# A change to a kernel

A Trainium2 kernel in raw Bass. Each change is traced through the code before it is run; then its result is given, and at the end why.

## The inputs

From the reference program:

~~~python
kernel_name = 'mk_decoder_preln_d1_seqx_r8_3a9c43'
~~~

The reference program's inputs, by name, type and shape:

~~~text
x: float32 [16, 128, 256]
ctx_2048: float32 [16, 128, 256]
L0_attn_Wq: float32 [256, 256]
L0_attn_Wk: float32 [256, 64]
L0_attn_Wv: float32 [256, 64]
L0_attn_Wo: float32 [256, 256]
L0_attn_head_scales: float32 [8]
L0_xattn_time_decay: float32 [256]
L0_xattn_time_first: float32 [256]
L0_ffn_w_gate: float32 [1024, 256]
L0_ffn_w_up: float32 [1024, 256]
L0_ffn_w_down: float32 [256, 1024]
~~~

## The kernel

This version passes the check below. Parts that the changes do not touch are left out, as marked.

~~~python
from contextlib import ExitStack
import numpy as np
import concourse.bass as bass
from concourse import mybir
F32 = mybir.dt.float32
F32R = mybir.dt.float32r
BF16 = mybir.dt.bfloat16
ALU = mybir.AluOpType
ACT = mybir.ActivationFunctionType
AX = mybir.AxisListType
P = 128
NB = 16
C = 256
KC = C // P
H, KVH, DH = 8, 2, 32
REP = H // KVH
# ... lines 17 to 22 left out
LN_EPS = 1e-5
# ... lines 24 to 27 left out
NP = NB // 2
TOK = 2 * P
T1 = P + 1
# ... lines 31 to 33 left out
def need(eng, sem, count):
    if count <= 0:
        return
    eng.wait_ge(sem, count)
# ... lines 38 to 41 left out
    return ap.broadcast_to(shape)
def upto(count, n):
# ... lines 44 to 62 stand in the diff
        def sb(name, shape, dt=F32):
            return ctx.enter_context(nc.sbuf_tensor(name, shape, dt))
        def two(name, shape, dt=F32):
            return [sb(f"{name}{p}", shape, dt) for p in range(2)]
        def sem(name):
            return ctx.enter_context(nc.semaphore(name))
        bank = [ctx.enter_context(nc.psum_tensor(f"bank{i}", [P, 512], F32)) for i in range(2)]
        wide = ctx.enter_context(nc.psum_tensor("wide", [P, 3, 1024], F32))
        x_res = sb("x_res", [P, NB, C])
# ... lines 72 to 75 left out
        dirs = sb("dirs", [P, 2 * H * 3])
# ... lines 77 to 104 left out
        decay = sb("decay", [P, KC * T1])
# ... lines 106 to 127 left out
        with ExitStack() as ph:
            def sa(name, shape, dt=F32):
                return [ph.enter_context(nc.sbuf_tensor(f"{name}{p}", shape, dt)) for p in range(2)]
# ... lines 131 to 136 left out
            xn = sa("a_xn", [P, C])
# ... lines 138 to 149 left out
            st6 = ph.enter_context(nc.sbuf_tensor("a_st6", [P, NB, 6], F32))
            mv = ph.enter_context(nc.sbuf_tensor("a_mv", [P, NB, 2], F32))
            ve = ph.enter_context(nc.sbuf_tensor("a_ve", [P, NB], F32))
            rstd = ph.enter_context(nc.sbuf_tensor("a_rstd", [P, NB], F32))
# ... lines 154 to 157 left out
            mx = sa("a_mx", [P, H])
# ... lines 159 to 170 left out
            carry = sa("b_carry", [P, 1])
            bst6 = sa("b_st6", [P, 6])
            bmv = sa("b_mv", [P, 2])
            bve = sa("b_ve", [P, 1])
            brstd = sa("b_rstd", [P, 1])
            bxn = sa("b_xn", [P, C])
            e_in = sa("b_e_in", [P, KC * T1])
            ev_in = sa("b_ev_in", [P, KC * T1])
            e_now = sa("b_e_now", [P, KC * P])
            ev_now = sa("b_ev_now", [P, KC * P])
            sum_e = sa("b_sum_e", [P, KC * T1])
            sum_ev = sa("b_sum_ev", [P, KC * T1])
            num = sa("b_num", [P, KC * P])
            dnm = sa("b_dnm", [P, KC * P])
            lnb = sa("b_ln", [P, KC * P])
            invb = sa("b_inv", [P, KC * P])
            y = sa("b_y", [P, KC * P])
            seg = lambda a, n: a[:, :].rearrange("c (s t) -> c s t", s=KC, t=n)
            lnd = sa("a_lnd", [P, REP * P])
            inv = sa("a_inv", [P, REP * P])
            att = sa("a_att", [P, REP * P])
            scores = wide[:, 0, :]
            scoresT = wide[:, 1, :]
            geo = wide[:, 2, :]
            rows = scores[:, 0:5 * P]
            turn, pj = bank[0], bank[1]
            pv_num, pv_den = bank[0], bank[1]
            wo_o = bank[1][:, 0:C]
            kt = wide[:, 2, 0:C]
            yt = bank[1][:, C:2 * C]
# ... lines 201 to 216 left out
        yo = two("c_yo", [P, C])
# ... lines 218 to 247 left out
        D = {n: sem(f"sc_{n}") for n in names}
        s_y = [sem(f"s_y{i}") for i in range(2)]
        with ExitStack() as ph:
# ... lines 251 to 298 left out
            def _(pool):
                pool.wait_ge(s_init, 19)
                def deviation(g):
                    pool.wait_ge(A["ve"], g + 1)
                    nc.gpsimd.tensor_tensor(rstd[:, 4 * g:4 * g + 4], ve[:, 4 * g:4 * g + 4], neg_half[:, :],
                                            ALU.pow).then_inc(A["rstd"], 1)
                deviation(0)
                pool.wait_ge(s_cld, 7 * 16)
                def normal(u, p):
                    need(pool, D["xn"], 2 * (u - 1))
                    need(pool, D["ve"], u + 1)
                    need(pool, D["mneg"], u + 1)
                    nc.gpsimd.tensor_tensor(c_rstd[p][:, :], c_ve[p][:, :], neg_half[:, 0:2], ALU.pow).then_inc(D["rstd"], 1)
                    need(pool, D["rstd"], u + 1)
                    nc.gpsimd.tensor_tensor(shift[p][:, :], mneg[p][:, :], c_rstd[p][:, :], ALU.mult).then_inc(D["shift"], 1)
                def scales(u, p):
                    need(pool, D["rs"], u + 1)
                    need(pool, D["ts"], u - 1)
                    nc.gpsimd.tensor_tensor(dg[p][:, :].rearrange("t (i s) -> t i s", i=2), spread(ident[:, :], 1, 2),
                                            spread(rs[p][:, :], 2, P), ALU.mult).then_inc(D["dg"], 1)
                def body(f, m, b, c, d):
                    if f is not None:
# ... lines 321 to 325 left out
                        nc.gpsimd.tensor_tensor(qk[p][:, :], rot_c[p][:, :], rot_s[p][:, :], ALU.add).then_inc(A["qk"], 1)
# ... lines 327 to 330 left out
                    if c is not None:
# ... lines 332 to 336 left out
                        nc.gpsimd.tensor_tensor(seg(ev_in[p], T1)[:, :, 1:T1], seg(e_in[p], T1)[:, :, 1:T1], v,
                                                ALU.mult).then_inc(B["ev"], 1)
                        need(pool, B["num"], u - 1)
                        need(pool, B["en"], KC * (u + 1))
                        nc.gpsimd.tensor_tensor(seg(ev_now[p], P), seg(e_now[p], P), v, ALU.mult).then_inc(B["evn"], 1)
# ... lines 342 to 347 left out
                    if b is not None:
                        u, p = b
                        need(pool, B["xn"], u - 1)
                        need(pool, B["ve"], u + 1)
                        nc.gpsimd.tensor_tensor(brstd[p][:, :], bve[p][:, :], neg_half[:, 0:1], ALU.pow).then_inc(B["rstd"], 1)
                def low(u, p, j):
                    if j == 0:
                        need(pool, D["had"], 2 * (u - 1))
                    need(pool, D["hi"], 4 * u + j + 1)
# ... lines 357 to 363 stand in the diff
                    if m is not None:
                        low(*m, 1)
                    if f is not None:
                        scales(*f)
                    if m is not None:
                        low(*m, 2)
                    if m is not None:
                        low(*m, 3)
                def attention(r):
                    if r == NB + 1:
                        scales(0, 0)
# ... lines 375 to 380 stand in the diff
                nc.scalar.preload_act_table_set("natural_log_exp_and_others")
                act.wait_ge(s_init, 19)
                def ternary(n):
                    act.wait_ge(s_wq, 3)
                    raw = w_raw_all[:, bass.ts(n, PIECE)]
                    nc.scalar.activation(raw, raw, ACT.Identity, scale=w_inv[:, bass.ds(n, 1)],
# ... lines 387 to 400 left out
                def scale2(u, p, i):
                    need(act, D["qs2"], 2 * u + i + 1)
                    need(act, D["t2"], 2 * (u - 1) + i + 1)
                    nc.scalar.activation(qm2[i][:, :], wide[:, 1 + i, :], ACT.Identity,
                                         scale=qs2[p][:, i:i + 1], bias=round_c[:, :]).then_inc(D["qm2"], 1)
# ... lines 406 to 409 left out
                def normed(u, p):
                    need(act, D["shift"], u + 1)
                    need(act, D["t"], u - 1)
                    if u < 2:
                        act.wait_ge(s_tern, PIECES - 2 + u)
                    for i in range(2):
                        nc.scalar.activation(c_xn[p][:, i, :], x_res[:, 2 * u + i, :], ACT.Identity,
                                             scale=c_rstd[p][:, i:i + 1], bias=shift[p][:, i:i + 1]).then_inc(D["xn"], 1)
                def turned(u, p):
                    need(act, D["t"], u + 1)
                    need(act, D["hx"], u - 1)
                    nc.scalar.copy(x3T[p][:, :], c_turn[:, :]).then_inc(D["x3T"], 1)
                def rounded(u, p):
                    need(act, D["qs"], u + 1)
                    need(act, D["qb"], u - 1)
                    for i in range(2):
                        nc.scalar.activation(qm[p][:, i * C:(i + 1) * C], hx[u][:, i * C:(i + 1) * C], ACT.Identity,
                                             scale=qs[p][:, i:i + 1], bias=round_c[:, :]).then_inc(D["qm"], 1)
# ... lines 428 to 436 left out
                def decays(u, p):
# ... lines 438 to 440 left out
                    need(act, B["se"], u - 1)
                    need(act, B["ev"], u - 1)
                    need(act, B["dnm"], u - 1)
                    need(act, B["evn"], u - 1)
                    for k in range(KC):
                        nc.scalar.activation(seg(e_in[p], T1)[:, k, 1:T1], kt[:, k * P:k * P + P], ACT.Exp,
                                             bias=guard_n[:, k:k + 1]).then_inc(B["e"], 1)
                    for k in range(KC):
                        nc.scalar.activation(seg(e_now[p], P)[:, k, 1:P], kt[:, k * P + 1:k * P + P], ACT.Exp,
                                             bias=first_g[:, k:k + 1]).then_inc(B["en"], 1)
                def geometric_weights(u, p):
# ... lines 452 to 457 stand in the diff
                        need(act, A["t1"], u + 1)
                        need(act, A["proj"], u - 1)
# ... lines 460 to 464 left out
                    if m is not None:
                        u, p = m
                        need(act, A["rows"], u + 1)
                        need(act, A["geo"], u - 1)
                        need(act, A["gd"], u - 1)
                        nc.scalar.copy(row_sb[p][:, :], rows[0:40, 0:3 * P]).then_inc(A["grow"], 1)
                        nc.scalar.copy(stack[p][0:64, :, :], rows[0:64, 3 * P:5 * P].rearrange("r (a t) -> r a t", a=2)).then_inc(A["stk"], 1)
# ... lines 472 to 477 left out
                    if f is not None:
                        u, p = f
                        need(act, A["rot"], 3 * (u + 1))
                        if u == 4:
# ... lines 482 to 495 stand in the diff
                        need(act, A["tq"], u - 1)
                        nc.scalar.copy(split_q[p][:, :].rearrange("t (h s d) -> t h s d", h=H, s=2)[:, :, 0, :],
                                       qk[p][:, 0:H * DH].rearrange("t (h d) -> t h d", h=H)).then_inc(A["hi"], 1)
                        nc.scalar.copy(split_k[p][:, 0:512 // 2].rearrange("t (g r d) -> t g r d", g=KVH, r=4),
                                       spread(qk[p][:, H * DH:QKW].rearrange("t (g d) -> t g d", g=KVH), 2, 4)).then_inc(A["hi"], 1)
                    if b is not None:
                        u, p = b
                        need(act, A["pd"], u + 1)
                        need(act, A["inv"], u - 1)
                        nc.scalar.activation(lnd[p][:, :], pv_den[:, :], ACT.Ln).then_inc(A["ln"], 1)
# ... lines 506 to 511 stand in the diff
                        decays(*c)
                    if m is not None:
# ... lines 514 to 516 left out
                        nc.scalar.activation(e_s[p][:, :], scoresT[:, :], ACT.Exp, scale=SCALE).then_inc(A["es"], 1)
                    if m is not None and m[0] == NB - 1:
                        geometric_weights(*m)
                    if f is not None:
# ... lines 521 to 523 left out
                        nc.scalar.copy(qkT[p][:, :], scores[:, :]).then_inc(A["qT"], 1)
# ... lines 525 to 528 left out
                        if u == 2:
                            act.wait_ge(s_dld, 2 * 16)
                            nc.scalar.activation(decay_w[:, :], decay_in[:, :], ACT.Exp).then_inc(s_dcy, 1)
                            act.wait_ge(s_dcy, 1)
                            nc.scalar.activation(decay_e[:, :], decay_w[:, :], ACT.Exp, scale=-1.0).then_inc(s_dcy, 1)
# ... lines 534 to 538 left out
                            nc.scalar.activation(w_junk, w_raw[n][:, :], ACT.Abs,
                                                 accum_out=w_abs[:, n:n + 1]).then_inc(s_wabs, 1)
# ... lines 541 to 553 stand in the diff
                    if m is not None:
                        high(*m, 1)
                    if m is not None:
                        silu(*m, 2)
                    if b is not None:
                        turned2(*b, 1)
                    if f is not None:
                        rounded(*f)
                    if h is not None:
                        scale2(*h, 0)
                    if m is not None:
                        high(*m, 2)
                    if m is not None:
                        silu(*m, 3)
                    if f is not None:
                        channels(*f)
                    if h is not None:
                        turned2(*h, 0)
# ... lines 572 to 579 stand in the diff
                    if r == NB - 1:
                        normed(0, 0)
                    if r == NB:
# ... lines 583 to 589 stand in the diff
                pe.wait_ge(s_idn, 16)
                def gate_up(u, p, j):
# ... lines 592 to 629 left out
                def turn_x(u, p):
                    need(pe, D["xn"], 2 * (u + 1))
                    need(pe, D["srow"], u)
                    need(pe, A["att"], NB - 2 if u == 0 else NB)
                    for k in range(KC):
                        for i in range(2):
                            at = (2 * k + i) * P
                            mm = nc.tensor.transpose(c_turn[:, at:at + P], c_xn[p][:, i, k * P:k * P + P], ident[:, :])
                    mm.then_inc(D["t"], 1)
                def transformed(u, p):
                    need(pe, D["x3T"], u + 1)
                    if u == 0:
                        pe.wait_ge(s_cst, 4)
                        need(pe, A["grow"], NB)
                    else:
                        need(pe, D["qm"], 2 * u)
                        need(pe, D["yo"], 2 * (u - 3))
                        need(pe, A["x1"], NB)
                        need(pe, B["x2"], NB - 2 + max(0, min(u - 2, 2)))
                    for i in range(2):
                        for k in range(KC):
                            mm = nc.tensor.matmul(hx[u][:, i * C:(i + 1) * C], x3T[p][:, (2 * k + i) * P:(2 * k + i + 1) * P],
                                                  had256[:, k, :], start=(k == 0), stop=(k == KC - 1))
                    mm.then_inc(D["hx"], 1)
                def turned_back(u, p):
                    need(pe, D["qb"], u + 1)
                    need(pe, D["yo"], 2 * (u - 3) + 1)
                    for k in range(KC):
                        for i in range(2):
                            at = (2 * k + i) * P
                            nc.tensor.transpose(turn_q[u][:, at:at + P], qb[p][:, i * C + k * P:i * C + k * P + P], ident_b[:, :])
                    need(pe, D["dg"], u + 1)
                    nc.tensor.matmul(turn_s[u], ones[:, :], dg[p][:, :], start=True, stop=True).then_inc(D["ts"], 1)
                def idle_work(dst, n):
                    for _ in range(n):
                        nc.tensor.matmul(dst[:, 0:P], ones[:, :], ones[:, :], start=True, stop=True)
                def context_out(u, p):
                    need(pe, B["y"], u + 1)
                    if u >= NB - 2:
                        need(pe, D["yo"], 2 * (u - NB + 1))
                        need(pe, D["qm"], 2 * (u - NB + 5))
                    need(pe, A["ln"], upto(u + 3, NB))
                    need(pe, A["x1"], upto(u + 2, NB))
                    need(pe, B["x2"], u)
                    for k in range(KC):
                        mm = nc.tensor.transpose(yt[:, k * P:k * P + P], y[p][:, k * P:k * P + P], ident[:, :])
                    mm.then_inc(B["yt"], 1)
                def keys(u, p):
                    need(pe, B["xn"], u + 1)
                    need(pe, A["eg"], upto(u + 2, NB))
                    need(pe, B["en"], KC * u)
# ... lines 681 to 683 left out
                def geometric(u, p):
                    need(pe, A["eg"], u)
                    need(pe, B["en"], KC * (u - 1))
# ... lines 687 to 696 left out
                def body(f, m, b, c, d):
# ... lines 698 to 802 left out
                    if f is not None:
# ... lines 804 to 808 left out
                        need(pe, A["mx"], u)
                        need(pe, A["stk"], u)
                        for j, sp in enumerate([split_q[p]] * 4 + [split_k[p]] * 4):
                            mm = nc.tensor.transpose(scores[:, j * P:j * P + P].bitcast(F32R),
                                                     sp[:, (j % 4) * P:(j % 4) * P + P], ident_r[:, :])
# ... lines 814 to 819 stand in the diff
                            pe.wait_ge(s_wox, REP)
                        need(pe, A["att"], u + 1)
                        need(pe, A["ln"], u + 1)
                        for i in range(REP):
# ... lines 824 to 848 stand in the diff
                        if f is None:
                            need(pe, D["srow"], NP)
                            need(pe, D["yo"], 2 * b[0] - 1)
# ... lines 852 to 856 left out
                    if f is not None:
                        turned_back(*f)
# ... lines 859 to 865 left out
                def attention(r):
                    body(*slots(r, NB, 5))
                    if r == NB:
                        transformed(0, 0)
                def pair(r):
                    if r in (3, 4):
                        context_out(NB - 5 + r, (r + 1) % 2)
                    feed(*slots(r, NP, 4))
                woven(attention, pair)
            @block.vector
            def _(dve):
# ... lines 877 to 888 left out
                for p in range(2):
                    nc.vector.memset(seg(e_in[p], T1)[:, :, 0:1], 0.0).then_inc(s_b0, 1)
                    nc.vector.memset(seg(ev_in[p], T1)[:, :, 0:1], 0.0).then_inc(s_b0, 1)
                    nc.vector.memset(seg(e_now[p], P)[:, :, 0:1], 1.0).then_inc(s_b0, 1)
                def statistics(g):
                    dve.wait_ge(s_xin[g], 16)
                    for u in range(4 * g, 4 * g + 4):
                        nc.vector.bn_stats(st6[:, u, :], x_res[:, u, :]).then_inc(A["st6"], 1)
                    dve.wait_ge(A["st6"], 4 * (g + 1))
                    for u in range(4 * g, 4 * g + 4):
                        nc.vector.bn_aggr(mv[:, u, :], st6[:, u, :]).then_inc(A["mv"], 1)
                    dve.wait_ge(A["mv"], 4 * (g + 1))
                    nc.vector.tensor_scalar(ve[:, 4 * g:4 * g + 4], mv[:, 4 * g:4 * g + 4, 1], LN_EPS, None,
                                            ALU.add).then_inc(A["ve"], 1)
# ... lines 903 to 905 left out
                def gated(u, p, j):
                    two_ = lambda a: a.rearrange("c (m t) -> c m t", m=2)
                    if j == 0:
                        need(dve, D["srow"], u + 1)
                    need(dve, D["g"], 4 * u + j + 1)
                    if u == 0:
                        dve.wait_ge(s_cst, 4)
                        dve.wait_ge(s_wox, REP)
                    need(dve, D["sl"], 4 * u + j - 1)
                    nc.vector.scalar_tensor_tensor(out=two_(z[j % 2][:, :]), in0=two_(gate), scalar=w_scale[:, 0:1],
                                                   in1=spread(s_row[p][:, :], 1, 2), op0=ALU.mult, op1=ALU.mult).then_inc(D["z"], 1)
                def hidden(u, p, j):
                    n = 4 * u + j
                    need(dve, D["sl"], n + 1)
                    need(dve, D["u"], n + 1)
                    need(dve, D["bf"], 2 * (n - 1))
                    nc.vector.tensor_tensor(hh[j % 2][:, :], up, sl[j % 2][:, :], ALU.mult).then_inc(D["h"], 1)
                    need(dve, D["h"], n + 1)
                    need(dve, D["hi"], n - 1)
                    need(dve, D["lo"], n - 1)
                    lo, hi = hh[j % 2][:, 0:TOK], hh[j % 2][:, TOK:2 * TOK]
                    nc.vector.tensor_tensor(hb[j % 2][:, 0:TOK], lo, hi, ALU.add).then_inc(D["bf"], 1)
                    nc.vector.tensor_tensor(hb[j % 2][:, TOK:2 * TOK], lo, hi, ALU.subtract).then_inc(D["bf"], 1)
# ... lines 929 to 934 left out
                def factors(u, p, i):
# ... lines 936 to 946 left out
                    nc.vector.tensor_scalar(os_[p][:, c], r2[p][:, c], w_scale[:, 2:3], 1.0 / 127.0,
                                            ALU.mult, ALU.mult).then_inc(D["os"], 1)
                    need(dve, D["rcp2"], n + 1)
                    need(dve, D["qm2"], n - 3 + 2 * i)
                    nc.vector.scalar_tensor_tensor(out=qs2[p][:, c], in0=rcp2[p][:, c], scalar=127.0, in1=fac[:, bass.ds(n, 1)],
                                                   op0=ALU.mult, op1=ALU.mult).then_inc(D["qs2"], 1)
                def residual(u, p, i):
# ... lines 954 to 956 left out
                    nc.vector.scalar_tensor_tensor(out=yo[i][:, :], in0=down[i], scalar=os_[p][:, i:i + 1],
                                                   in1=x_res[:, 2 * u + i, :], op0=ALU.mult, op1=ALU.add).then_inc(D["yo"], 1)
                def pair_stats(u, p):
                    need(dve, B["x2"], 2 * u + 2)
                    need(dve, D["mv"], 2 * (u - 1))
                    for i in range(2):
                        nc.vector.bn_stats(c_st6[p][:, i, :], x_res[:, 2 * u + i, :]).then_inc(D["st6"], 1)
                    need(dve, D["rstd"], u - 1)
                    need(dve, D["xn"], 2 * (u - 1))
                    need(dve, D["st6"], 2 * (u + 1))
                    nc.vector.memset(c_ve[p][:, :], LN_EPS).then_inc(D["eps"], 1)
                    for i in range(2):
                        nc.vector.bn_aggr(c_mv[p][:, i, :], c_st6[p][:, i, :]).then_inc(D["mv"], 1)
                    need(dve, D["eps"], u + 1)
                    need(dve, D["mv"], 2 * (u + 1))
                    nc.vector.tensor_scalar(mneg[p][:, :], c_mv[p][:, :, 0], -1.0, None, ALU.mult).then_inc(D["mneg"], 1)
                    nc.vector.tensor_tensor(c_ve[p][:, :], c_mv[p][:, :, 1], c_ve[p][:, :], ALU.add).then_inc(D["ve"], 1)
                def pair_scale(u, p):
                    need(dve, D["hx"], u + 1)
                    need(dve, D["amc"], u - 1)
                    nc.vector.tensor_reduce(am[p][:, :], hx[u].rearrange("t (i c) -> t i c", i=2), AX.X, ALU.max,
                                            apply_absolute_value=True).then_inc(D["am"], 1)
                    need(dve, D["am"], u + 1)
                    need(dve, D["rs"], u - 1)
                    nc.vector.tensor_scalar(amc[p][:, :], am[p][:, :], Q_EPS, None, ALU.max).then_inc(D["amc"], 1)
                    need(dve, D["amc"], u + 1)
                    nc.vector.reciprocal(rcp[p][:, :], amc[p][:, :]).then_inc(D["rcp"], 1)
                    need(dve, D["rcp"], u + 1)
                    need(dve, D["qm"], 2 * (u - 1))
                    nc.vector.tensor_scalar(qs[p][:, :], rcp[p][:, :], 127.0, None, ALU.mult).then_inc(D["qs"], 1)
                    need(dve, D["dg"], u - 1)
                    need(dve, D["fac"], u - 1)
                    nc.vector.tensor_scalar(rs[p][:, :], amc[p][:, :], 1.0 / 127.0, None, ALU.mult).then_inc(D["rs"], 1)
                    need(dve, D["rs"], u + 1)
                    nc.vector.tensor_scalar(fac[:, bass.ts(u, 2)], rs[p][:, :], w_scale[:, 1:2], None, ALU.mult).then_inc(D["fac"], 1)
                def context_now(u, p):
                    need(dve, B["num"], u + 1)
                    need(dve, B["inv"], u + 1)
                    need(dve, B["yt"], u)
                    nc.vector.tensor_tensor(y[p][:, :], num[p][:, :], invb[p][:, :], ALU.mult).then_inc(B["y"], 1)
                def context_add(u, p):
# ... lines 998 to 1038 stand in the diff
                        need(dve, A["qk"], u - 1)
                        nc.vector.tensor_tensor(rot_c[p][:, :], pj[:, 0:QKW], cos_t[:, :], ALU.mult).then_inc(A["rot"], 1)
                        half = lambda a: a.rearrange("t (h s d) -> t h s d", h=NQK, s=2)
                        for s in range(2):
                            nc.vector.tensor_tensor(half(rot_s[p][:, :])[:, :, s, :], half(pj[:, 0:QKW])[:, :, 1 - s, :],
                                                    half(sin_t[:, :])[:, :, s, :], ALU.mult).then_inc(A["rot"], 1)
                        if u == 4:
                            nc.vector.tensor_scalar(w_scale[:, :], bank[1][:, PW:PW + 3], 1.0 / (P * NW), Q_EPS,
                                                    ALU.mult, ALU.max).then_inc(s_wq, 1)
# ... lines 1048 to 1056 left out
                    if m is not None:
                        u, p = m
                        need(dve, A["cmx"], u + 1)
                        nc.vector.tensor_tensor(ra[p][:, :], g_row[p][0:8, :], cmax[p][0:8, :], ALU.mult).then_inc(A["rab"], 1)
                        nc.vector.tensor_tensor(rb[p][:, :], g_row[p][32:40, :], cmax[p][32:40, :], ALU.mult).then_inc(A["rab"], 1)
# ... lines 1062 to 1070 left out
                    if f is not None:
# ... lines 1072 to 1079 left out
                        nc.vector.tensor_tensor(
                            kv[:, 1], spread(qk[p][:, H * DH:QKW].rearrange("t (g d) -> t g d", g=KVH), 2, 4),
                            kv[:, 0].bitcast(F32), ALU.subtract).then_inc(A["lo"], 1)
                    if m is not None:
# ... lines 1084 to 1087 left out
                        nc.vector.tensor_tensor(*diagonal(p), ALU.mult).then_inc(A["gd"], 1)
                    if b is not None:
                        u, p = b
                        need(dve, A["pn"], u + 1)
                        need(dve, A["inv"], u + 1)
                        need(dve, A["wo"], u)
# ... lines 1094 to 1099 stand in the diff
                        need(dve, A["dir"], u - 1)
                        qv = qk[p][:, :].rearrange("t (h d) -> t h d", h=NQK)
                        signed = dirs[:, :].rearrange("t (s h d) -> t s h d", s=2, h=H)
                        dv = dq[p][:, :].rearrange("t (a s h d) -> t a s h d", a=2, s=2, h=H)
                        nc.vector.tensor_tensor(dv[:, 0], spread(qv[:, 0:H, 0:3], 1, 2), signed, ALU.mult).then_inc(A["dq"], 1)
                        for g in range(KVH):
                            r = slice(g * REP, (g + 1) * REP)
                            nc.vector.tensor_tensor(dv[:, 1, :, r, :], spread(spread(qv[:, H + g, 0:3], 1, REP), 1, 2),
                                                    signed[:, :, r, :], ALU.mult).then_inc(A["dq"], 1)
                        need(dve, A["dq"], 3 * (u + 1))
                        need(dve, A["rows"], u - 1)
                        need(dve, A["hl"], 4 * (u - 1))
                        nc.vector.tensor_reduce(proj_v[p], dv, AX.X, ALU.add).then_inc(A["dir"], 1)
                    if e is not None and e[0] == 2:
                        dve.wait_ge(s_wold, 4 * KVH * 16)
                        nc.vector.tensor_scalar(head_mix[0:64, :], hs_in[0:64, :], -1.0, 1.0, ALU.mult, ALU.add).then_inc(s_mix, 1)
                        nc.vector.tensor_copy(head_mix[64:P, :], hs_in[64:P, :]).then_inc(s_mix, 1)
                        dve.wait_ge(s_mix, 2)
                        for i, h in enumerate((0, 2, 1, 3)):
                            nc.vector.tensor_scalar(w_o[:, i, :], w_o_raw[:, h, :], head_mix[:, h:h + 1], None,
                                                    ALU.mult).then_inc(s_wox, 1)
# ... lines 1121 to 1129 left out
                    if e is not None:
                        u, p = e
                        need(dve, A["t1"], u - 1)
                        if u % 4 == 0:
                            dve.wait_ge(A["rstd"], u // 4 + 1)
                        nc.vector.tensor_scalar(xn[p][:, :], x_res[:, u, :], mv[:, u, 0:1], rstd[:, bass.ds(u, 1)],
                                                ALU.subtract, ALU.mult).then_inc(A["xn"], 1)
# ... lines 1137 to 1140 left out
                        nc.vector.tensor_copy(ident_b[:, :], ident[:, :]).then_inc(s_cst, 1)
                        nc.vector.tensor_copy(pick_neg[:, :], pick_f[:, :]).then_inc(s_cst, 1)
# ... lines 1143 to 1155 stand in the diff
                        nc.vector.memset(decay[:, :], 0.0).then_inc(s_grd, 1)
                        dve.wait_ge(s_grd, 2)
                        nc.vector.tensor_scalar(guard_n[:, :], guard[:, :], -1.0, None, ALU.mult).then_inc(s_grd, 1)
                        nc.vector.tensor_tensor(first_g[:, :], first_in[:, :], guard[:, :], ALU.subtract).then_inc(s_grd, 1)
                        dve.wait_ge(s_dcy, 2)
                        for k in range(KC):
# ... lines 1162 to 1183 stand in the diff
                        pair_stats(*f)
                    if m is not None:
                        hidden(*m, 0)
                    if f is not None and f[0] in (3, 4):
                        context_add(NB - 5 + f[0], (f[0] + 1) % 2)
                    if m is not None:
                        gated(*m, 1)
                    if b is not None:
                        factors(*b, 1)
                    if m is not None:
                        hidden(*m, 1)
                    if h is not None:
                        largest(*h, 0)
                    if m is not None:
                        gated(*m, 2)
                    if f is not None:
                        pair_scale(*f)
                    if h is not None:
                        factors(*h, 0)
                    if m is not None:
                        hidden(*m, 2)
                    if b is not None:
                        residual(*b, 0)
                    if m is not None:
                        gated(*m, 3)
                        hidden(*m, 3)
                    if h is not None:
                        largest(*h, 1)
                    if b is not None:
                        residual(*b, 1)
# ... lines 1214 to 1224 stand in the diff
    f = (pos * inv[None, :]).astype(np.float32)
    cos, sin = np.cos(f).astype(np.float32), np.sin(f).astype(np.float32)
# ... lines 1227 to 1235 left out
    diag = np.zeros((104, H, P), np.float32)
    pick = np.zeros((40, H, P), np.float32)
# ... lines 1238 to 1277 left out
~~~

## The check

Each version is built for the chip and then run in the instruction-level simulator with its race detector on. The run must end, and the outputs must be finite and agree with the reference within bounds. A version can fail by a data race, a semaphore race, a deadlock, NaN or inf, wrong values, a read of memory that it has not written, or a refusal by the build. The simulator fills memory that was never written with NaN and refuses most reads of bytes that still belong to an earlier tile.

## Change 1, to the kernel above

~~~diff
--- before.py
+++ after.py
@@ -44,19 +44,14 @@
     return min(count, n)
 def slots(r, n, stages):
     return [(r - s, (r - s) % 2) if 0 <= r - s < n else None for s in range(stages)]
-def woven(attention, pair, late=None):
-    for r in range(NB + 2):
+def woven(attention, pair, finish=None):
+    for r in range(NB + 3):
         attention(r)
     pair(1)
-    attention(NB + 2)
     pair(2)
-    if late:
-        late(NB - 2)
-    attention(NB + 3)
-    pair(3)
-    if late:
-        late(NB - 1)
-    for r in range(4, NP + 3):
+    if finish:
+        finish()
+    for r in range(3, NP + 3):
         pair(r)
 def decoder_layer(nc, t, out):
     with ExitStack() as ctx:
@@ -357,7 +352,7 @@
                     nc.gpsimd.tensor_tensor(h_lo[p][:, j::FQ, :], hb[j % 2][:, :].rearrange("c (m t) -> c m t", m=2),
                                             h_hi[p][:, j::FQ, :].bitcast(F32), ALU.subtract).then_inc(D["lo"], 1)
                 def feed(f, m, h, b):
-                    if f is not None:
+                    if f is not None and f[0] > 1:
                         normal(*f)
                     if m is not None:
                         low(*m, 0)
@@ -375,6 +370,8 @@
                     if r == NB - 1:
                         normal(0, 0)
                     body(*slots(r, NB, 5))
+                    if r == NB + 1:
+                        normal(1, 1)
                 woven(attention, lambda r: feed(*slots(r, NP, 4)))
             @block.scalar
             def _(act):
@@ -452,6 +449,13 @@
                     need(act, A["geo"], u + 1)
                     need(act, A["pn"], u - 1)
                     nc.scalar.activation(e_g[p][:, :], geo[:, :], ACT.Exp).then_inc(A["eg"], 1)
+                def context_inverse(u, p):
+                    need(act, B["dnm"], u + 1)
+                    need(act, B["inv"], u - 1)
+                    nc.scalar.activation(lnb[p][:, :], dnm[p][:, :], ACT.Ln).then_inc(B["ln"], 1)
+                    need(act, B["ln"], u + 1)
+                    need(act, B["y"], u - 1)
+                    nc.scalar.activation(invb[p][:, :], lnb[p][:, :], ACT.Exp, scale=-1.0).then_inc(B["inv"], 1)
                 def body(f, m, b, c, d):
                     if f is not None:
                         u, p = f
@@ -482,14 +486,8 @@
                             act.wait_ge(s_wq, 1)
                         need(act, A["vn"], u - 1)
                         nc.scalar.copy(v_in[p][:, :], pj[:, QKW:PW]).then_inc(A["v"], 1)
-                    if d is not None:
-                        u, p = d
-                        need(act, B["dnm"], u + 1)
-                        need(act, B["inv"], u - 1)
-                        nc.scalar.activation(lnb[p][:, :], dnm[p][:, :], ACT.Ln).then_inc(B["ln"], 1)
-                        need(act, B["ln"], u + 1)
-                        need(act, B["y"], u - 1)
-                        nc.scalar.activation(invb[p][:, :], lnb[p][:, :], ACT.Exp, scale=-1.0).then_inc(B["inv"], 1)
+                    if d is not None and m is not None:
+                        context_inverse(*d)
                     if f is not None:
                         u, p = f
                         need(act, A["qk"], u + 1)
@@ -506,6 +504,8 @@
                         need(act, A["ln"], u + 1)
                         need(act, A["att"], u - 1)
                         nc.scalar.activation(inv[p][:, :], lnd[p][:, :], ACT.Exp, scale=-1.0).then_inc(A["inv"], 1)
+                    if d is not None and m is None and d[0] < NB - 2:
+                        context_inverse(*d)
                     if c is not None and m is not None:
                         decays(*c)
                     if c is not None and m is None:
@@ -541,13 +541,13 @@
                 def feed(f, m, h, b):
                     if m is not None:
                         silu(*m, 0)
-                    if f is not None:
+                    if f is not None and f[0] > 1:
                         normed(*f)
                     if m is not None:
                         silu(*m, 1)
                     if m is not None:
                         high(*m, 0)
-                    if f is not None:
+                    if f is not None and f[0] > 1:
                         turned(*f)
                     if b is not None:
                         scale2(*b, 1)
@@ -572,8 +572,6 @@
                     if m is not None:
                         high(*m, 3)
                 def attention(r):
-                    if r >= NB + 2:
-                        nc.scalar.preload_act_table_set("natural_log_exp_and_others")
                     if r == NB:
                         turned(0, 0)
                     body(*slots(r, NB, 5))
@@ -583,7 +581,14 @@
                         rounded(0, 0)
                     if r == NB + 1:
                         channels(0, 0)
-                woven(attention, lambda r: feed(*slots(r, NP, 4)))
+                        normed(1, 1)
+                    if r == NB + 2:
+                        turned(1, 1)
+                def finish():
+                    nc.scalar.preload_act_table_set("natural_log_exp_and_others")
+                    for u in (NB - 2, NB - 1):
+                        context_inverse(u, u % 2)
+                woven(attention, lambda r: feed(*slots(r, NP, 4)), finish)
             @block.tensor
             def _(pe):
                 pe.wait_ge(s_init, 19)
@@ -814,6 +819,8 @@
                         mm.then_inc(A["tq"], 1)
                     if m is not None and m[0] == NB - 1:
                         geometric(*m)
+                    if b is not None and b[0] == NB - 1:
+                        turned_back(0, 0)
                     if b is not None:
                         u, p = b
                         if u == 0:
@@ -824,25 +831,27 @@
                             mm = nc.tensor.matmul(wo_o, att[p][:, i * P:i * P + P], w_o[:, i, :],
                                                   start=(i == 0), stop=(i == REP - 1))
                         mm.then_inc(A["wo"], 1)
-                    if b is not None and b[0] == NB - 1:
-                        turned_back(0, 0)
                     if d is not None and d[0] < NB - 2:
                         context_out(*d)
+                    if b is not None and b[0] == NB - 1:
+                        turn_x(1, 1)
                 def feed(f, m, h, b):
                     done = NP if f is None else f[0]
                     if m is not None:
                         gate_up(*m, 0)
+                    if f is not None and f[0] == 1:
+                        transformed(*f)
                     if h is not None:
                         hadamard(*h, 0, 0)
                     if m is not None:
                         gate_up(*m, 1)
                     if h is not None:
                         hadamard(*h, 0, 1)
-                    if f is not None:
+                    if f is not None and f[0] > 1:
                         turn_x(*f)
                     if m is not None:
                         gate_up(*m, 2)
-                    if f is not None:
+                    if f is not None and f[0] > 1:
                         transformed(*f)
                     if b is not None:
                         turn2(*b, 1)
@@ -998,41 +1007,67 @@
                     need(dve, B["yt"], u + 1)
                     need(dve, A["wo"], upto(u + 3, NB))
                     nc.vector.tensor_tensor(x_res[:, u, :], x_res[:, u, :], yt, ALU.add).then_inc(B["x2"], 1)
-                def body(e, f, m, b, c, d):
+                def scans(u, p):
+                    need(dve, B["e"], KC * (u + 1))
+                    need(dve, B["dnm"], u)
+                    nc.vector.tensor_tensor_scan(sum_e[p][:, :], decay[:, :], e_in[p][:, :], 0.0,
+                                                 ALU.mult, ALU.add).then_inc(B["se"], 1)
+                    need(dve, B["ev"], u + 1)
+                    need(dve, B["num"], u)
+                    nc.vector.tensor_tensor_scan(sum_ev[p][:, :], decay[:, :], ev_in[p][:, :], 0.0,
+                                                 ALU.mult, ALU.add).then_inc(B["sev"], 1)
+                def denominator(u, p):
+                    need(dve, B["se"], u + 1)
+                    need(dve, B["en"], KC * (u + 1))
+                    need(dve, B["ln"], u)
+                    nc.vector.tensor_tensor(seg(dnm[p], P), seg(sum_e[p], T1)[:, :, 0:P], seg(e_now[p], P),
+                                            ALU.add).then_inc(B["dnm"], 1)
+                def numerator(u, p):
+                    need(dve, B["sev"], u + 1)
+                    need(dve, B["evn"], u + 1)
+                    need(dve, B["y"], u)
+                    nc.vector.tensor_tensor(seg(num[p], P), seg(sum_ev[p], T1)[:, :, 0:P], seg(ev_now[p], P),
+                                            ALU.add).then_inc(B["num"], 1)
+                def body(e, f, m, b, c, d, g):
                     if d is not None:
-                        u, p = d
-                        need(dve, B["e"], KC * (u + 1))
-                        need(dve, B["dnm"], u)
-                        nc.vector.tensor_tensor_scan(sum_e[p][:, :], decay[:, :], e_in[p][:, :], 0.0,
-                                                     ALU.mult, ALU.add).then_inc(B["se"], 1)
-                        need(dve, B["ev"], u + 1)
-                        need(dve, B["num"], u)
-                        nc.vector.tensor_tensor_scan(sum_ev[p][:, :], decay[:, :], ev_in[p][:, :], 0.0,
-                                                     ALU.mult, ALU.add).then_inc(B["sev"], 1)
+                        scans(*d)
+                    if g is not None and g[0] < NB - 2:
+                        context_add(*g)
+                    if c is not None:
+                        u, p = c
+                        need(dve, A["wo"], u + 1)
+                        need(dve, B["yt"], u - 1)
+                        nc.vector.tensor_tensor(x_res[:, u, :], x_res[:, u, :], wo_o, ALU.add).then_inc(A["x1"], 1)
+                    if c is not None:
+                        u, p = c
+                        need(dve, A["x1"], u + 1)
+                        need(dve, B["mv"], u - 1)
+                        need(dve, B["carry"], u - 1)
+                        nc.vector.memset(carry[p][:, :], 0.0).then_inc(B["carry"], 1)
+                        nc.vector.bn_stats(bst6[p][:, :], x_res[:, u, :]).then_inc(B["st6"], 1)
+                        need(dve, B["rstd"], u - 1)
+                        need(dve, B["xn"], u - 1)
+                        need(dve, B["st6"], u + 1)
+                        nc.vector.memset(bve[p][:, :], LN_EPS).then_inc(B["eps"], 1)
+                        nc.vector.bn_aggr(bmv[p][:, :], bst6[p][:, :]).then_inc(B["mv"], 1)
+                        need(dve, B["eps"], u + 1)
+                        need(dve, B["mv"], u + 1)
+                        nc.vector.tensor_tensor(bve[p][:, :], bmv[p][:, 1:2], bve[p][:, :], ALU.add).then_inc(B["ve"], 1)
+                    if m is not None:
+                        u, p = m
+                        need(dve, A["s"], u + 1)
+                        need(dve, A["rows"], u - 1)
+                        nc.vector.tensor_reduce(mx[p][:, :], scores[:, :].rearrange("t (h s) -> t h s", h=H),
+                                                AX.X, ALU.max).then_inc(A["mx"], 1)
                     if c is not None:
                         u, p = c
                         need(dve, B["rstd"], u + 1)
                         need(dve, B["kt"], u - 1)
                         nc.vector.tensor_scalar(bxn[p][:, :], x_res[:, u, :], bmv[p][:, 0:1], brstd[p][:, :],
                                                 ALU.subtract, ALU.mult).then_inc(B["xn"], 1)
-                    if m is not None:
-                        u, p = m
-                        need(dve, A["s"], u + 1)
-                        need(dve, A["rows"], u - 1)
-                        nc.vector.tensor_reduce(mx[p][:, :], scores[:, :].rearrange("t (h s) -> t h s", h=H),
-                                                AX.X, ALU.max).then_inc(A["mx"], 1)
                     if d is not None:
-                        u, p = d
-                        need(dve, B["se"], u + 1)
-                        need(dve, B["en"], KC * (u + 1))
-                        need(dve, B["ln"], u)
-                        nc.vector.tensor_tensor(seg(dnm[p], P), seg(sum_e[p], T1)[:, :, 0:P], seg(e_now[p], P),
-                                                ALU.add).then_inc(B["dnm"], 1)
-                        need(dve, B["sev"], u + 1)
-                        need(dve, B["evn"], u + 1)
-                        need(dve, B["y"], u)
-                        nc.vector.tensor_tensor(seg(num[p], P), seg(sum_ev[p], T1)[:, :, 0:P], seg(ev_now[p], P),
-                                                ALU.add).then_inc(B["num"], 1)
+                        denominator(*d)
+                        numerator(*d)
                     if f is not None:
                         u, p = f
                         need(dve, A["proj"], u + 1)
@@ -1094,6 +1129,8 @@
                         nc.vector.tensor_tensor(att[p][:, :], pv_num[:, :], inv[p][:, :], ALU.mult).then_inc(A["att"], 1)
                     if d is not None and d[0] < NB - 2:
                         context_now(*d)
+                    if b is not None and b[0] == NB - 1:
+                        pair_stats(1, 1)
                     if f is not None:
                         u, p = f
                         need(dve, A["qk"], u + 1)
@@ -1143,13 +1180,6 @@
                     if e is not None and e[0] == 9:
                         dve.wait_ge(s_ffc, 2 * 16)
                         nc.vector.tensor_copy(had512[:, :, :].rearrange("p a b -> p (a b)"), had_f[:, :]).then_inc(s_cst, 1)
-                    if d is not None and d[0] < NB - 2:
-                        context_add(*d)
-                    if b is not None:
-                        u, p = b
-                        need(dve, A["wo"], u + 1)
-                        need(dve, B["yt"], u - 1)
-                        nc.vector.tensor_tensor(x_res[:, u, :], x_res[:, u, :], wo_o, ALU.add).then_inc(A["x1"], 1)
                     if e is not None and e[0] == 3:
                         dve.wait_ge(s_dld, 2 * 16)
                         nc.vector.tensor_scalar(guard[:, :], first_in[:, :], 0.0, None, ALU.max).then_inc(s_grd, 1)
@@ -1162,22 +1192,18 @@
                             nc.vector.tensor_scalar(decay[:, k * T1 + 1:(k + 1) * T1],
                                                     ones[:, :],
                                                     decay_e[:, k:k + 1], None, ALU.mult).then_inc(s_grd, 1)
-                    if b is not None:
-                        u, p = b
-                        need(dve, A["x1"], u + 1)
-                        need(dve, B["mv"], u - 1)
-                        need(dve, B["carry"], u - 1)
-                        nc.vector.memset(carry[p][:, :], 0.0).then_inc(B["carry"], 1)
-                        nc.vector.bn_stats(bst6[p][:, :], x_res[:, u, :]).then_inc(B["st6"], 1)
-                        need(dve, B["rstd"], u - 1)
-                        need(dve, B["xn"], u - 1)
-                        need(dve, B["st6"], u + 1)
-                        nc.vector.memset(bve[p][:, :], LN_EPS).then_inc(B["eps"], 1)
-                        nc.vector.bn_aggr(bmv[p][:, :], bst6[p][:, :]).then_inc(B["mv"], 1)
-                        need(dve, B["eps"], u + 1)
-                        need(dve, B["mv"], u + 1)
-                        nc.vector.tensor_tensor(bve[p][:, :], bmv[p][:, 1:2], bve[p][:, :], ALU.add).then_inc(B["ve"], 1)
                 def feed(f, m, h, b):
+                    if f is not None and f[0] == 1:
+                        gated(*m, 0)
+                        gated(*m, 1)
+                        hidden(*m, 0)
+                        gated(*m, 2)
+                        hidden(*m, 1)
+                        pair_scale(*f)
+                        gated(*m, 3)
+                        hidden(*m, 2)
+                        hidden(*m, 3)
+                        return
                     if m is not None:
                         gated(*m, 0)
                     if f is not None:
@@ -1214,11 +1240,20 @@
                 def attention(r):
                     if r == NB - 3:
                         pair_stats(0, 0)
-                    body(*slots(r + 1, NB, 6))
+                    body(*slots(r + 1, NB, 7))
                     if r == NB:
                         pair_scale(0, 0)
+                def pair(r):
+                    if r == 2:
+                        scans(NB - 1, (NB - 1) % 2)
+                    feed(*slots(r, NP, 4))
+                def finish():
+                    denominator(NB - 1, (NB - 1) % 2)
+                    context_now(NB - 2, NB % 2)
+                    numerator(NB - 1, (NB - 1) % 2)
+                    context_now(NB - 1, (NB - 1) % 2)
                 attention(-1)
-                woven(attention, lambda r: feed(*slots(r, NP, 4)), lambda u: context_now(u, u % 2))
+                woven(attention, pair, finish)
 def constants():
     pos = np.arange(P, dtype=np.float32)[:, None]
     inv = (1.0 / np.float32(10000.0) ** (np.arange(0, DH, 2, dtype=np.float32) / np.float32(DH))).astype(np.float32)
~~~

### Trace

**Step 1. Hunks in diff order.**
- `woven`: attention runs 0..18, then `pair(1)`, `pair(2)`, `finish`, `pair(3..10)`. `attention(19)` and `late` go.
- Pool: `normal` in `feed` only for f>1; `normal(1,1)` after the body of r=17.
- ACT: `context_inverse` becomes a function (semaphores B ln, B inv). It is called in the body with m present, or after the b block for d<14, or in `finish` for 14 and 15.
- ACT `feed`: `normed` and `turned` only for f>1. `normed(1,1)` moves to r=17 and `turned(1,1)` to r=18. The table preload moves to `finish`.
- PE: `turned_back(0,0)` goes before the wo matmuls. `turn_x(1,1)` goes at the end of r=17. `transformed(1)` follows `gate_up(0,0)`.
- DVE: scans, denominator and numerator become functions. `context_add` moves to slot g, x1 and the statistics to slot c, and xn goes after mx. `pair_stats(1,1)` sits in r=17. There is a new `feed` order for f=1, plus `pair` and `finish`.

**Step 2. Is every unit still covered?** DVE calls `slots(r + 1, NB, 7)`, so e=r+1, f=r, m=r-1, b=r-2, c=r-3, d=r-4, g=r-5.
At r=18, c=15, d=14, g=13. Unit 15's scans are in `pair(2)`, and its denominator and numerator in `finish`. `context_now` covers d<14 in the body, then 14 and 15. `context_add` covers g<14, and f=3, 4 give 14 and 15. The x1 of unit 15 is at r=18.
On ACT, d=12 at r=16 has m=15 and takes the first call. d=13 at r=17 takes the second call. d=14 at r=18 takes neither, and `finish` does 14 and 15. Each unit runs once, in order.

**Step 3. Can the later statistics stall Pool?** Pool's b block at r does `need(pool, B["ve"], u + 1)` for u=r-2, and DVE now produces that at the top of r+1.
Before it, DVE r+1 does `scans(r-3)`, which waits for e (ACT, round r) and ev (Pool's c block, ahead of b). Then `context_add(r-4)` waits for yt from PE's `context_out` in round r, and x1(r-2) waits for wo from PE round r.
None of these needs Pool past its b block. xn then takes rstd from Pool round r. The chain ends.

**Step 4. Does DVE read wo_o while PE writes yt in bank 1?** In round r PE does wo(r-2), then `context_out(r-4)`, whose wait is `need(pe, A["x1"], upto(u + 2, NB))`. That covers units to r-3 only, not r-2.
On DVE r+1, `context_add(r-4)` comes first with `need(dve, B["yt"], u + 1)`, and x1(r-2) follows it on the same FIFO queue. So both reads start after the transposes. In the other direction, `need(dve, A["wo"], upto(u + 3, NB))` holds the yt read until wo(r-2) is finished. The Trainium skill's PSUM page makes any such overlap a collision, so this order matters.
Then wo(b) needs att(b), which DVE issues after x1(b-1). Clean.

**Step 5. Do the next bank-1 writes wait for the later reads?** pj in round r+1, and pv_den at r=16 and 17, must follow x1(r-2). Those PE lines are left out. What shows is that x1 still precedes mx and xn on DVE, so a wait on x1, x2, mx or xn still implies both reads. The only DVE signals that now precede x1 in its round are the scans (B se, sev). At r=17, old x1(14) came late in round 16, and keys(14) needs xn, still after x1(14). No printed line breaks this.

**Step 6. xn after mx.** mx waits on `A["s"]` from PE, and PE's keys wait on xn. If PE issued keys before the scores, a cycle would form, and that order is left out. ACT takes rows(m) before `decays(c)`, which fits scores first.

**Step 7. Early pair 1.** `pair_stats(1,1)` at r=17 needs x2≥4, long met. Pool's `normal(1,1)` follows brstd(15), which waits for ve 16 at the top of DVE r=18. That needs wo(15) and yt(13), both issued on PE before `turn_x(1,1)`. `normed(1,1)` needs shift 2, and `turn_x(1,1)` needs xn 4, srow 1 (ACT `channels(0,0)`, before `normed`) and att 16. PE then issues keys(15), for which xn 16 is reachable. No cycle.
`turned(1,1)` needs t 2. `transformed(1)` needs x3T 2, qm 2, x1 16 and x2 14, all from round 18 or before.

**Step 8. `turned_back(0,0)` ahead of wo.** It no longer follows the att 16 and ln 16 waits. Its operands qb and dg come from round 16 and from Pool's `scales(0,0)` at the start of r=17, so it does not hang. If `turn_q[0]` or `turn_s[0]` lay in bank 0 or bank 1, it would meet att(15) or ln(15) reading pv_num or pv_den. The definitions are left out. They are indexed by u, as is `hx`, whose u=0 entry waits on `A["grow"]`, a reader of the scores region; that points away from those banks for u=0. Undecided by print.

**Step 9. DVE order in `pair(1)`.** f=1, m=0, and h and b are None, so the early return drops nothing. `gated(1)` now precedes `hidden(0)`. It needs g 2 and sl 0 and writes z[1]. g and u are separate counts, and the gate half needs only gate's reader z to be done, unless left-out `gate_up` lines wait for h first. `gated(2)` needs sl 1 and `hidden(1)` u 2. `gated(3)` needs sl 2, from `silu(1)`. `hidden(2)` needs sl 3: ACT's `silu(2)` follows `high(1)`, fed by `hidden(1)`. `rounded(1)` needs qs 2 from `pair_scale(1)`, ahead of `gated(3)`. `scales(1)` needs rs 2, from the same place. Closed but for the gate half.

**Step 10. `finish`.** `scans(15)` needs dnm 15 and num 15 (r=18), and e and ev (r=18). `denominator(15)` needs ln 15, from ACT's `context_inverse(14)`, whose dnm 15 is there. `context_inverse(15)` needs dnm 16 and y 14.
`context_now(14)` needs num 15, inv 15 and yt 14. `numerator(15)` needs y 15, just produced.
`context_now(15)` needs yt 15, that is `context_out(14)` at the head of PE's `pair(3)`. That wants y 15 (done), qm 6 (`rounded(2)`, pair 2) and x2 14. Nothing it needs stands behind `context_now(15)`. It ends.
The preload of the ln/exp set precedes these Ln and Exp calls; `decays(15)` at r=18 runs before any silu.

**Step 11. Buffer reuse.** `decays(15)` needs se, ev, dnm and evn at 14, all met in round 17. lnb, invb and y alternate by parity with waits u-1 or stronger. bst6, bmv, bve and carry keep their waits with the moved block. `pair_stats(1,1)` writes the second halves of pairs whose first halves were already written at r=13; where they lie is not printed.

**Step 12. Weighing.** No fault follows from the printed lines. The riskiest moved access is x1's read of wo_o beside `context_out` in bank 1, closed by `need(dve, B["yt"], u + 1)` in the preceding `context_add`. What remains is the bank of `turn_q[0]` (a race) and the order inside PE's left-out lines (a deadlock). The forecast is a pass.

Verdict before the run: it passes the check (chance of passing: 75 in 100).

### Result

The version failed with a data race.

~~~text
PsumBankConflict: PSUM bank conflict (core 0): DVE READ(bank1) and the earlier PE WRITE(bank1) both use PSUM bank 1, partitions 0-31, and nothing orders them: the earlier instruction is PE instruction #1437 and engine DVE is only synchronized with PE instructions through #1435.
Prior Instruction I-3995 :  PE Matmult out=[dt.float32@bank1_set+384:[[512, 128], [1, 128]]] in=[dt.float32@ident_set:[[128, 128], [1, 128]], dt.float32@b_y1_set+128:[[256, 128], [1, 128]]] start_tensor_calc=True stop_tensor_calc=True is_transpose=True tile_size=(128, 128) tile_position=(0, 0)  update:S[sb_yt]++1
Current Instruction I-6582 : DVE TensorScalarPtr wait:S[sc_dn]>=2 out=[dt.float32@c_yo1_set:[[256, 128], [1, 256]]] in=[dt.float32@bank1_set:[[512, 128], [1, 256]], dt.float32@c_os0_set+1:[[2, 128], [1, 1]], dt.float32@x_res_set+256:[[4096, 128], [1, 256]]] op0=AluOpType.mult reverse0=False op1=AluOpType.add reverse1=False apply_transpose=False is_tensor_scalar_addr=False is_scalar_tensor_tensor=True is_tensor_tensor_scan=False negate_second_output=False  update:S[sc_yo]++1
~~~

## Trying a fix

The message pairs DVE's `residual(0, 0, 1)`, reading bank 1 after `D["dn"]` 2, with PE #1437, the second transpose of `context_out(15)`: it reads `y[1]` and writes column 384. DVE knows PE only through #1435. The old `late(NB - 1)` issued `context_now(15)` after `pair(3)`, hence after that residual, so PE's wait for `B["y"]` 16 covered it. The change makes `woven` call `finish` before `pair(3)`, which gives `y` 16 early. The printed wait `2 * (u - NB + 1)` is 0 for u=15, and `qm` 8 and `x2` 15 do not cover the residual. The repair must hold `context_out(15)` until `D["yo"]` is 2. Changing this wait keeps the early `finish`. `context_out(14)` precedes the first residuals and needs 0.

~~~diff
--- before.py
+++ after.py
@@ -672,5 +672,5 @@
                     need(pe, B["y"], u + 1)
                     if u >= NB - 2:
-                        need(pe, D["yo"], 2 * (u - NB + 1))
+                        need(pe, D["yo"], 2 * (u - NB + 2))
                         need(pe, D["qm"], 2 * (u - NB + 5))
                     need(pe, A["ln"], upto(u + 3, NB))
~~~

For u=15 PE now waits for both residuals of pair 0, so the bank 1 read ends before the transposes start. DVE gives `yo` 2 in its `pair(3)`, and PE asks at the head of `pair(4)`; the old `y` 16 came later still, so no new cycle should arise. For u=14 the count is 0. `hx[3]` stays covered by `qm` 8. What remains is some left-out reader that also leaned on the late `y`, which seems unlikely. Chance of passing: 88 in 100.

The patched version passed the check.

The run confirms that yo 2 at `context_out(15)` closes the reported conflict, with no new fault in the simulator; a chip was not tried. The wait is a real order, so the fault is cured. It gives up an overlap of unit 15's transposes with pair 0's residuals, which the passing kernel also lacked; the change stays whole. The remark on `hx[3]` was not tested alone.

## Why change 1 failed

A TensorE write and a VectorE read of one bank and quadrant must be ordered, even on disjoint columns. The check demands this, and the Trainium skill's PSUM page measures error 1004 and wrong data when they overlap, so a chip is exposed. Before the change, DVE's in-order queue gave the order: y 16 was raised only after the residuals of `pair(3)`, which made the zero `yo` wait harmless.

The trace in hindsight. Step 10 is where it went wrong. It traced `context_now(15)` in its new place in `finish` and concluded "Nothing it needs stands behind `context_now(15)`. It ends." That tests only for deadlock. It never asked what y 16 had stood for when it came after `pair(3)`, and never evaluated the `yo` wait in `context_out(15)`, although the presence of that line shows that `yt` must follow some residual reads.

Steps 4 and 5 treated bank 1 only against `wo_o`, `pj` and `pv_den`, and step 12 ranked the `wo_o` read as the riskiest. Step 5 also has a false sentence, apart from this fault: `context_add` raises `B["x2"]` just before x1 in the same round, so the scans are not the only signals ahead of x1, and a wait on that x2 implies the `yt` read but not the `wo_o` read of x1. The step's claim that a wait on x2 "still implies both reads" is therefore false as well.

The two doubts of step 12, the bank of `turn_q[0]` and a deadlock on PE, are in lines that the patched version keeps, and it passes; that settles neither for a chip.

To carry over. When an increment moves earlier on its engine's queue, list each instruction it used to follow and check that every waiter on it is still ordered after those it relied on, by another wait or by a chain of waits and queue order. Evaluate each such wait's count, since one of 0 or less does nothing here.
